# A change to a kernel

A Trainium2 kernel in raw Bass. Each change is traced through the code before it is run; then its result is given, and at the end why.

## The inputs

From the reference program:

~~~python
kernel_name = 'mk_lm_tower_d1_tok_ids1024_r4_f4419e'
~~~

The reference program's inputs, by name, type and shape:

~~~text
x: int32 [64, 128]
L0_tok_emb: float32 [8000, 256]
L0_tok_Wq: float32 [256, 256]
L0_tok_bq: float32 [256]
L0_tok_Wk: float32 [256, 256]
L0_tok_bk: float32 [256]
L0_tok_Wv: float32 [256, 256]
L0_tok_bv: float32 [256]
L0_tok_Wo: float32 [256, 256]
L0_tok_bo: float32 [256]
L0_attn_B_w: float32 [64, 256]
L0_attn_C_w: float32 [256, 64]
L0_attn_gate_w: float32 [256, 256]
L0_attn_gate_b: float32 [256]
L0_attn_log_decay: float32 [256]
L0_ffn_weight: float32 [256, 256]
~~~

## The kernel

This version passes the check below. Parts that the changes do not touch are left out, as marked.

~~~python
from contextlib import ExitStack
import concourse.bass as bass
from concourse import mybir
fp32 = mybir.dt.float32
f32r = mybir.dt.float32r
i32 = mybir.dt.int32
ALU = mybir.AluOpType
ACT = mybir.ActivationFunctionType
AX = mybir.AxisListType
BATCH, SEQ = 64, 128
VOCAB, D = 8000, 256
HEADS = 16
HD = D // HEADS
STATE = 64
P = 128
C = D // P
PAIRS = BATCH // 2
STEPS = 8
HPS = 4
HP = HEADS // 2
VW = 32
# ... lines 22 to 27 left out
def build(nc, x, emb, wqT, bq, wkT, bk, wvT, bv, woT, bo, b_w, c_wT, gate_wT, gate_b, log_decay, ffn_wT, out):
    ctx = ExitStack()
    with ctx:
        def sb(name, shape, dt=fp32):
            return ctx.enter_context(nc.sbuf_tensor(name, shape, dt))
        def bank(name):
            return ctx.enter_context(nc.psum_tensor(name, [P, 512], fp32))
        def sem(name):
            return ctx.enter_context(nc.semaphore(name))
        ident = sb("ident", [P, P])
        neg_half = sb("neg_half", [P, 2])
        raw = [sb(f"raw{i}", [P, C, D]) for i in range(3)]
        wk, wq, wv, wg, wo, ws = ([sb(f"{n}{part}", [P, C, D], f32r) for part in "hl"]
                                  for n in ("wk", "wq", "wv", "wg", "wo", "ws"))
        wf_sign = sb("wf_sign", [P, C, D], f32r)
        bw_sb, cw_sb = sb("bw_sb", [STATE, D]), sb("cw_sb", [STATE, D])
        bq_raw, bk_col, ld_col = (sb(n, [P, C]) for n in ("bq_raw", "bk_col", "ld_col"))
        bq_col = sb("bq_col", [P, C])
        e_ld, e_ld1, decay = sb("e_ld", [P, C]), sb("e_ld1", [P, C]), sb("decay", [P, C])
        powers = sb("powers", [P, C, SEQ])
        powers_tok = sb("powers_tok", [P, D])
        earlier_raw, earlier = sb("earlier_raw", [P, SEQ]), sb("earlier", [P, SEQ], f32r)
        ones_col = sb("ones_col", [P, 2])
        gb_row = sb("gb_row", [P, D])
        zero_col = sb("zero_col", [P, 1])
        bv_rows, bo_row = sb("bv_rows", [P, 2, D]), sb("bo_row", [P, D])
        x_raw = sb("x_raw", [BATCH, SEQ], i32)
        x_wrap, x_sum, x_clip = (sb(n, [BATCH, SEQ]) for n in ("x_wrap", "x_sum", "x_clip"))
# ... lines 56 to 63 stand in the diff
        v_wide = [sb(f"v_wide{p}", [P, 2, 2, VROW]) for p in range(2)]
        row_sum = [sb(f"row_sum{p}", [P, 2, HEADS]) for p in range(2)]
        neg_max = [sb(f"neg_max{p}", [P, HPS]) for p in range(2)]
        probs = [sb(f"probs{p}", [P, HPS, SEQ]) for p in range(2)]
        probsT = [[sb(f"probsT{p}{n}", [P, HPS, SEQ]) for n in range(2 if p < AHEAD else 1)] for p in range(STEPS)]
        inv_sum, inv_wide = sb("inv_sum", [P, 2, HALF, 2]), sb("inv_wide", [P, 2 * HEADS, HD])
        inv_rows, ctx_feat = sb("inv_rows", [P, C * 2 * SEQ]), sb("ctx_feat", [P, C, 2, SEQ])
        h0 = [sb(f"h0{p}", [P, 2, D]) for p in range(2)]
        h1 = sb("h1", [P, 2, D])
        stats1, stats2 = sb("stats1", [P, 2, 6]), sb("stats2", [P, 2, 6])
# ... lines 74 to 84 stand in the diff
        ps_c = bank("ps_c")
        g0, g1, g2, g3 = (bank(f"ps_g{i}") for i in range(4))
        stacked = [sem(f"stacked{p}") for p in range(2)]
        zeroed = sem("zeroed")
        raw_loaded = [sem(f"raw_loaded{i}") for i in range(3)]
        w_high, w_low = sem("w_high"), sem("w_low")
        w_loaded, small_loaded, x_loaded = sem("w_loaded"), sem("small_loaded"), sem("x_loaded")
        const_step, const_ready, ids_step, ids_fin = sem("const_step"), sem("const_ready"), sem("ids_step"), sem("ids_fin")
# ... lines 93 to 122 stand in the diff
        def exists(pair):
            return not isinstance(pair, int) or 0 <= pair < PAIRS
        def await_event(eng, semaphore, per, pair, nth):
            if exists(pair):
                eng.wait_ge(semaphore, pair * per + nth)
        def await_dma(eng, semaphore, pair, par):
            if exists(pair):
                eng.wait_ge(semaphore, pair * 8 + (16 - 8 * par))
        def await_stack(eng, pair, par):
            if exists(pair):
                eng.wait_ge(stacked[par], pair * 72 + (144 - 72 * par))
        def turns(eng, turn, ahead=()):
            for t in range(-2, 6):
                for at, prepare in ahead:
                    if t == at:
                        prepare()
                turn(t, t % 2)
# ... lines 140 to 146 stand in the diff
        @block.sync
# ... lines 148 to 154 stand in the diff
            sp.dma_start(cw_sb[:], c_wT).then_inc(w_loaded, 16)
            for i in range(3):
# ... lines 157 to 171 stand in the diff
                            for row in rows:
# ... lines 173 to 183 stand in the diff
        @block.gpsimd
        def _(pool):
            nc.gpsimd.memset(ident[:], 0.0).then_inc(const_step, 1)
            pool.wait_ge(const_step, 1)
            nc.gpsimd.affine_select(out=ident[:], in_=ident[:], compare_op=ALU.not_equal, fill=1.0, base=0,
# ... lines 189 to 199 left out
            def copy_ids(pair, par):
                if not exists(pair):
                    return
                for b in range(2):
                    await_dma(pool, gathered[par][b], pair - 2, par)
# ... lines 205 to 208 left out
            def gather(pair, par):
                if not exists(pair):
                    return
                for b in range(2):
# ... lines 213 to 254 stand in the diff
            turns(pool, turn)
        @block.scalar
        def _(act):
            for n, (dst, src) in enumerate(((bq_raw, bq), (bk_col, bk), (ld_col, log_decay))):
                act.dma_start(dst[:], src).then_inc(small_loaded, 16)
            for b in range(2):
                act.dma_start(bv_rows[:, b], bv.partition_broadcast(P)).then_inc(small_loaded, 16)
            act.dma_start(bo_row[:], bo.partition_broadcast(P)).then_inc(small_loaded, 16)
            act.dma_start(gb_row[:], gate_b.partition_broadcast(P)).then_inc(small_loaded, 16)
            def high_part(dst, src):
                nc.scalar.copy(dst[:], src[:]).then_inc(w_high, 1)
            for i, w in enumerate((wk, wq, wv)):
                act.wait_ge(raw_loaded[i], 16)
                if w is wq:
                    nc.scalar.mul(wq[0][:], raw[i][:], SCALE).then_inc(w_high, 1)
                else:
                    high_part(w[0], raw[i])
# ... lines 272 to 285 stand in the diff
                        await_event(act, dve_max, STEPS, t, s + 1)
                        p2, s2 = before(t, s, 2)
# ... lines 288 to 290 left out
                        for j in range(HPS):
                            at = s % 4 * HPS + j
                            taken = None if s in SUMMED else row_sum[par][:, s // 4, at:at + 1]
                            last = nc.scalar.activation(probs[s % 2][:, j], ps_s[s % 2][:, j * SEQ:j * SEQ + SEQ],
                                                        ACT.Exp, bias=neg_max[s % 2][:, j:j + 1], accum_out=taken)
                        last.then_inc(act_exp, 1)
                def move_probsT(s):
                    pair, st = before(t, s, 2)
                    if exists(pair):
                        await_event(act, pe_pT, STEPS, pair, st + 1)
                        await_event(act, pe_pv, 1, pair - (2 if st < AHEAD else 1), 1)
                        vp = par if s >= 2 else 1 - par
                        nc.scalar.copy(probsT[st][vp if st < AHEAD else 0][:], ps_t[:]).then_inc(act_pT, 1)
                def move_inverse(pair):
                    if exists(pair):
                        await_event(act, pe_inv, 1, pair, 1)
                        await_event(act, dve_ctx, 1, pair - 1, 1)
                        nc.scalar.copy(inv_rows[:], g2[:]).then_inc(act_inv, 1)
                def move_ctx(pair):
# ... lines 310 to 315 stand in the diff
                        await_event(act, filled, 1, pair, 1)
                        await_event(act, freed, 1, pair - 1, 1)
                        nc.scalar.copy(dst[:], src[:]).then_inc(done, 1)
                move_probsT(0)
                exponentials(0)
                move_probsT(1)
                exponentials(1)
                move_probsT(2)
                move_block(t + 1, xT[0], g3, pe_x, pe_v, act_x)
                exponentials(2)
# ... lines 326 to 358 stand in the diff
        def _(dve):
            nc.vector.memset(powers[:, :, 0:1], 0.5).then_inc(prep_step, 1)
            nc.vector.memset(zero_col[:], 0.0).then_inc(prep_step, 1)
            for par in range(2):
                nc.vector.memset(v_wide[par][:], 0.0).then_inc(prep_step, 1)
            dve.wait_ge(prep_step, 4)
            dve.wait_ge(x_loaded, 16)
            nc.vector.tensor_scalar(x_wrap[:], x_raw[:], 0.0, float(VOCAB), ALU.is_lt, ALU.mult).then_inc(ids_step, 1)
# ... lines 367 to 372 left out
            def low_part(part, src, n):
                dve.wait_ge(w_high, n)
                nc.vector.tensor_tensor(part[1][:], src, part[0][:].bitcast(fp32), ALU.subtract).then_inc(w_low, 1)
            low_part(wk, raw[0][:], 1)
            dve.wait_ge(w_high, 2)
            nc.vector.scalar_tensor_tensor(wq[1][:], raw[1][:], SCALE, wq[0][:].bitcast(fp32), ALU.mult,
# ... lines 379 to 385 stand in the diff
                nc.vector.reciprocal(decay[:], e_ld1[:]).then_inc(prep_step, 1)
                dve.wait_ge(prep_step, 6)
                for c in range(C):
# ... lines 389 to 407 stand in the diff
                        await_event(dve, pe_scores, STEPS, t, s + 1)
                        p2, s2 = before(t, s, 2)
                        await_event(dve, act_exp, STEPS, p2, s2 + 1)
                        nc.vector.tensor_reduce(neg_max[s % 2][:], ps_s[s % 2][:].rearrange("p (h k) -> p h k", h=HPS),
                                                axis=AX.X, op=ALU.max, negate=True).then_inc(dve_max, 1)
                def low_features(pair, parts, block, high_done, freed, done):
# ... lines 414 to 419 left out
                def norm_stats(pair, h, done_h, stats, done_st):
                    await_event(dve, done_h, 1, pair, 1)
                    for b in range(2):
                        nc.vector.bn_stats(stats[:, b], h[:, b]).then_inc(done_st, 1)
                def await_stats(pair, done_st, used):
                    await_event(dve, used, 1, pair - 1, 1)
                    await_event(dve, done_st, 2, pair, 2)
                def norm_moments(stats, mv, ve, done_mv, done_ve, pair):
                    for b in range(2):
                        nc.vector.bn_aggr(mv[:, b], stats[:, b]).then_inc(done_mv, 1)
                    await_event(dve, done_mv, 2, pair, 2)
                    nc.vector.tensor_scalar(ve[:], mv[:, :, 1], EPS, None, ALU.add).then_inc(done_ve, 1)
                def sums(s):
                    if exists(t):
                        await_event(dve, act_exp, STEPS, t, s + 1)
                        nc.vector.tensor_reduce(row_sum[par][:, s // 4, s % 4 * HPS:s % 4 * HPS + HPS], probs[s % 2][:],
                                                axis=AX.X, op=ALU.add).then_inc(dve_sum, 1)
# ... lines 437 to 450 left out
                def split_low(low, block, bias, high, high_done, done):
                    await_event(dve, high_done, C, t + 1, C)
                    await_stack(dve, t, par)
                    for c in range(C):
                        nc.vector.scalar_tensor_tensor(low[:, c], block[:, c * 256:c * 256 + 256], bias[:, c:c + 1],
                                                       high[:, c].bitcast(fp32), ALU.add,
                                                       ALU.subtract).then_inc(done, 1)
                maxima(0)
                if exists(t - 2):
                    await_event(dve, pe_o, 1, t - 2, 1)
                    nc.vector.tensor_tensor(h0[par][:], g2[:].rearrange("p (b d) -> p b d", b=2),
                                            bo_row[:].unsqueeze(1).to_broadcast([P, 2, D]),
# ... lines 463 to 484 stand in the diff
                if exists(t):
                    await_event(dve, pe_v, 1, t, 1)
                    await_event(dve, pe_pv, 1, t - 2, 1)
                    nc.vector.tensor_tensor(
                        v_wide[par][:, :, :, HD:VROW].rearrange("p b a (i w) -> p (b a) i w", w=VW)[:, :, :, 0:HD],
# ... lines 490 to 530 stand in the diff
        def _(pe):
            def mm(dst, lhsT, rhs, first=True, last=True):
                return nc.tensor.matmul(dst, lhsT, rhs, start=first, stop=last)
            pe.wait_ge(const_ready, 1)
            pe.wait_ge(ids_fin, 1)
            nc.tensor.transpose(ps_s[0][:, 0:BATCH], x_clip[:], ident[0:BATCH, 0:BATCH]).then_inc(ids_turned, 1)
            pe.wait_ge(w_loaded, 16 * 2)
            for c in range(C):
                last = mm(ps_c[:, c * D:c * D + D], bw_sb[:, c * P:c * P + P], cw_sb[:])
# ... lines 540 to 552 stand in the diff
            PARTS = ((0, 0), (0, 1), (1, 0))
            def feature_major(dst, weight, src, done):
                for c in range(C):
                    terms = [(k, w, x) for k in range(C) for w, x in PARTS]
                    for n, (k, w, x) in enumerate(terms):
                        last = mm(dst[:, c * 256:c * 256 + 256], weight[w][:, k, c * P:c * P + P],
                                  src[x][:, k].rearrange("p b s -> p (b s)"), n == 0, n == len(terms) - 1)
                last.then_inc(done, 1)
            def token_major(dst, weight, src, parts, done):
                for b in range(2):
                    at = dst[:, b * D:b * D + D]
                    terms = [(src[x][:, k, b], weight[w][:, k]) for k in range(C) for w, x in parts]
                    for n, (tokens, columns) in enumerate(terms):
                        last = mm(at, tokens, columns, n == 0, n == len(terms) - 1)
                last.then_inc(done, 1)
            def to_features(dst, src, done):
                for c in range(C):
                    for b in range(2):
                        at = (2 * c + b) * SEQ
                        last = nc.tensor.transpose(dst[:, at:at + SEQ], src(b)[:, c * P:c * P + P], ident[:])
                last.then_inc(done, 1)
            def turn(t, par):
# ... lines 575 to 611 left out
                def invert_rows(dst):
# ... lines 613 to 620 left out
                    last.then_inc(pe_inv, 1)
                def await_first(*events):
                    for semaphore, per, pair, nth in events:
                        if exists(pair):
                            await_event(pe, semaphore, per, pair, nth)
                            return
                def attention(s):
# ... lines 628 to 638 stand in the diff
                attention(2)
# ... lines 640 to 686 stand in the diff
    import concourse.bacc as bacc
    from concourse.bass_utils import run_bass_kernel_spmd
    def turned(w):
        return np.ascontiguousarray(np.asarray(w).T)
    def column(b):
        return turned(np.asarray(b).reshape(C, P))
# ... lines 693 to 710 left out
~~~

## The check

Each version is built for the chip and then run in the instruction-level simulator with its race detector on. The run must end, and the outputs must be finite and agree with the reference within bounds. A version can fail by a data race, a semaphore race, a deadlock, NaN or inf, wrong values, a read of memory that it has not written, or a refusal by the build. The simulator fills memory that was never written with NaN and refuses most reads of bytes that still belong to an earlier tile.

## Change 1, to the kernel above

~~~diff
--- before.py
+++ after.py
@@ -56,8 +56,8 @@
         tok_ids = sb("tok_ids", [P, BATCH], i32)
         id_col = [[sb(f"id_col{p}{b}", [P, 1], i32) for b in range(2)] for p in range(2)]
         x_emb = [[sb(f"x_emb{p}{b}", [P, D]) for b in range(2)] for p in range(2)]
-        xT, ctxT, xn1T, xn2T = ([sb(f"{n}{part}", [P, C, 2, SEQ], f32r) for part in "hl"]
-                                for n in ("xT", "ctxT", "xn1T", "xn2T"))
+        xT, ctxT, xn2T = ([sb(f"{n}{part}", [P, C, 2, SEQ], f32r) for part in "hl"]
+                                for n in ("xT", "ctxT", "xn2T"))
         k_high, k_low, q_high, q_low = (sb(n, [P, C, 2 * SEQ], f32r) for n in ("k_high", "k_low", "q_high", "q_low"))
         q_stack = [sb(f"q_stack{p}", [P, HP, 2 * SEQ], f32r) for p in range(2)]
         k_stack = [sb(f"k_stack{p}", [P, HP, 2, 2 * SEQ], f32r) for p in range(2)]
@@ -74,11 +74,15 @@
         mv1, mv2 = sb("mv1", [P, 2, 2]), sb("mv2", [P, 2, 2])
         ve1, ve2 = sb("ve1", [P, 2]), sb("ve2", [P, 2])
         rs1, rs2 = sb("rs1", [P, 2]), sb("rs2", [P, 2])
-        xn1, xn2 = sb("xn1", [P, 2, D]), sb("xn2", [P, 2, D])
+        xn2 = sb("xn2", [P, 2, D])
         gate_in, gate_tanh = sb("gate_in", [P, 2, D]), sb("gate_tanh", [P, 2, D])
-        state_in = sb("state_in", [P, 2, D])
+        state_mid, state_in = sb("state_mid", [P, 2, D]), sb("state_in", [P, 2, D])
+        gate_row, state_row = sb("gate_row", [P, D]), sb("state_row", [P, D])
+        gate_bias = sb("gate_bias", [P, 2, D])
+        row_mean = sb("row_mean", [P, C + 1])
         state_high, state_low = (sb(f"state_{n}", [P, 2, D], f32r) for n in ("high", "low"))
         gated = sb("gated", [P, 2, D])
+        wo_cent, bo_cent, wo_turned, bo_turned, ws_raw = xn2, gated[:, 0], gate_in, gate_tanh, state_mid
         y = [sb(f"y{p}", [P, 2, D]) for p in range(2)]
         ps_s = [bank(f"ps_s{p}") for p in range(2)]
         ps_t = bank("ps_t")
@@ -93,30 +97,31 @@
         ids_turned, ids_ready, wstate_mm, prep_step, prep_done = (sem("ids_turned"), sem("ids_ready"), sem("wstate_mm"),
                                                       sem("prep_step"), sem("prep_done"))
         exp_ld, act_prep, powers_made, powers_turned = sem("exp_ld"), sem("act_prep"), sem("powers_made"), sem("powers_turned")
+        means_made, wo_centred, ws_copied = sem("means_made"), sem("wo_centred"), sem("ws_copied")
+        wo_flipped, turned_copied, fold_made, rows_copied = (sem("wo_flipped"), sem("turned_copied"), sem("fold_made"),
+                                                            sem("rows_copied"))
         earlier_made, dve_gate = sem("earlier_made"), sem("dve_gate")
         col_copied, rs1_done, rs2_done = sem("col_copied"), sem("rs1_done"), sem("rs2_done")
         gathered = [[sem(f"gathered{p}{b}") for b in range(2)] for p in range(2)]
         stored = [sem(f"stored{p}") for p in range(2)]
         pe_x, pe_k, pe_q, pe_v = sem("pe_x"), sem("pe_k"), sem("pe_q"), sem("pe_v")
         pe_scores, pe_pT, pe_pv = sem("pe_scores"), sem("pe_pT"), sem("pe_pv")
-        pe_inv, pe_o, pe_xn1T = sem("pe_inv"), sem("pe_o"), sem("pe_xn1T")
+        pe_inv, pe_o = sem("pe_inv"), sem("pe_o")
         pe_gate, pe_state, pe_sums, pe_xn2T, pe_ffn = (sem("pe_gate"), sem("pe_state"), sem("pe_sums"),
                                                         sem("pe_xn2T"), sem("pe_ffn"))
         dve_sum = sem("dve_sum")
         act_x, act_exp, act_pT, act_inv = sem("act_x"), sem("act_exp"), sem("act_pT"), sem("act_inv")
-        act_ctxT, act_xn1T, act_tanh, act_xn2T = sem("act_ctxT"), sem("act_xn1T"), sem("act_tanh"), sem("act_xn2T")
+        act_ctxT, act_tanh, act_xn2T = sem("act_ctxT"), sem("act_tanh"), sem("act_xn2T")
         dve_max, dve_v, dve_inv, dve_ctx = (sem("dve_max"), sem("dve_v"), sem("dve_inv"),
                                                      sem("dve_ctx"))
-        dve_h0, dve_st1, dve_mv1, dve_ve1, pool_xn1 = (sem("dve_h0"), sem("dve_st1"), sem("dve_mv1"), sem("dve_ve1"),
-                                                      sem("pool_xn1"))
+        dve_h0, dve_st1, dve_mv1, dve_ve1 = (sem("dve_h0"), sem("dve_st1"), sem("dve_mv1"), sem("dve_ve1"))
         pool_h1, dve_st2, dve_mv2, dve_ve2, pool_xn2 = (sem("pool_h1"), sem("dve_st2"), sem("dve_mv2"), sem("dve_ve2"),
                                                       sem("pool_xn2"))
-        centred1, centred2 = sem("centred1"), sem("centred2")
+        centred2, dve_mid, bias_step, pool_bias = sem("centred2"), sem("dve_mid"), sem("bias_step"), sem("pool_bias")
         act_khi, act_qhi = sem("act_khi"), sem("act_qhi")
         dve_ctxlo = sem("dve_ctxlo")
         pool_inv = sem("pool_inv")
-        dve_klo, dve_qlo, dve_xlo, dve_xn1lo, dve_xn2lo = (sem("dve_klo"), sem("dve_qlo"), sem("dve_xlo"),
-                                                           sem("dve_xn1lo"), sem("dve_xn2lo"))
+        dve_klo, dve_qlo, dve_xlo, dve_xn2lo = sem("dve_klo"), sem("dve_qlo"), sem("dve_xlo"), sem("dve_xn2lo")
         state_highs, state_lows = sem("state_highs"), sem("state_lows")
         dve_in, dve_gated, dve_y = sem("dve_in"), sem("dve_gated"), sem("dve_y")
         block = ctx.enter_context(nc.Block())
@@ -140,7 +145,7 @@
             with eng.Fori(3, PAIRS // 2 - 1) as body:
                 turn(body * 2, 0)
                 turn(body * 2 + 1, 1)
-            for t in range(PAIRS - 2, PAIRS + 4):
+            for t in range(PAIRS - 2, PAIRS + 3):
                 turn(t, t % 2)
         def before(t, s, back):
             return (t, s - back) if s >= back else (t - 1, s - back + STEPS)
@@ -148,7 +153,7 @@
         def _(sp):
             sp.dma_start(x_raw[:], x).then_inc(x_loaded, 16)
             chunked = [w.rearrange("(c p) o -> p c o", p=P)
-                       for w in (wkT, wqT, wvT, gate_wT, ffn_wT, woT)]
+                       for w in (wkT, wqT, wvT, woT, gate_wT, ffn_wT)]
             for i in range(3):
                 sp.dma_start(raw[i][:], chunked[i]).then_inc(raw_loaded[i], 16)
             sp.dma_start(bw_sb[:], b_w).then_inc(w_loaded, 16)
@@ -157,15 +162,20 @@
                 sp.wait_ge(w_low, i + 1)
                 sp.dma_start(raw[i][:], chunked[3 + i]).then_inc(raw_loaded[i], 16)
             def turn(t, par):
-                if exists(t - 4):
-                    await_event(sp, dve_y, 1, t - 4, 1)
-                    dst = out.rearrange("(n b) p d -> n p b d", b=2)[t - 4]
-                    sp.dma_start(dst, y[par][:]).then_inc(stored[par], 16)
+                if exists(t - 3):
+                    await_event(sp, dve_y, 1, t - 3, 1)
+                    dst = out.rearrange("(n b) p d -> n p b d", b=2)[t - 3]
+                    sp.dma_start(dst, y[1 - par][:]).then_inc(stored[1 - par], 16)
                 if exists(t + 1):
                     nxt = 1 - par
                     if isinstance(t, int) and t < 1:
                         sp.wait_ge(zeroed, 2 * t + 4)
                     await_event(sp, pe_scores, STEPS, t - 1, STEPS)
+                    for half_done, src, rows in ((act_qhi, q_high, (0, 2)), (dve_qlo, q_low, (1,))):
+                        await_event(sp, half_done, C, t + 1, C)
+                        for row in rows:
+                            sp.dma_start(q_stack[nxt][row:P:4].bitcast(fp32),
+                                         src[:].bitcast(fp32)).then_inc(stacked[nxt], 16)
                     for half_done, src, rows in ((act_khi, k_high, (0, 1)), (dve_klo, k_low, (2,))):
                         await_event(sp, half_done, C, t + 1, C)
                         for a in range(2):
@@ -173,11 +183,6 @@
                                 at = slice(64 * a + row, 64 * a + 64, 4)
                                 sp.dma_start(k_stack[nxt][at, :, a].bitcast(fp32),
                                              src[64 * a:64 * a + 64].bitcast(fp32)).then_inc(stacked[nxt], 16)
-                    for half_done, src, rows in ((act_qhi, q_high, (0, 2)), (dve_qlo, q_low, (1,))):
-                        await_event(sp, half_done, C, t + 1, C)
-                        for row in rows:
-                            sp.dma_start(q_stack[nxt][row:P:4].bitcast(fp32),
-                                         src[:].bitcast(fp32)).then_inc(stacked[nxt], 16)
             turns(sp, turn)
             for par in range(2):
                 sp.wait_ge(stored[par], 16 * (PAIRS // 2))
@@ -213,42 +218,51 @@
                     nc.gpsimd.indirect_dma_start(
                         x_emb[par][b][:], None, emb,
                         bass.IndirectOffsetOnAxis(ap=id_col[par][b][:], axis=0)).then_inc(gathered[par][b], 16)
-            def normalise(pair, prev, h, mv, ve, rs, xn, freed, centred, rs_done, done):
-                await_event(pool, freed, 1, prev, 1)
-                nc.gpsimd.tensor_tensor(xn[:], h[:], mv[:, :, 0:1].to_broadcast([P, 2, D]),
-                                        ALU.subtract).then_inc(centred, 1)
+            def scale(pair, ve, rs, rs_done):
                 nc.gpsimd.tensor_tensor(rs[:], ve[:], neg_half[:], ALU.pow).then_inc(rs_done, 1)
-                await_event(pool, centred, 1, pair, 1)
-                await_event(pool, rs_done, 1, pair, 1)
-                nc.gpsimd.tensor_tensor(xn[:], xn[:], rs[:].unsqueeze(2).to_broadcast([P, 2, D]),
-                                        ALU.mult).then_inc(done, 1)
             def turn(t, par):
                 copy_ids(t + 2, par)
-                if exists(t - 3):
+                if exists(t - 2):
+                    await_event(pool, dve_ve1, 1, t - 2, 1)
                     await_event(pool, dve_in, 1, t - 3, 1)
-                    await_event(pool, pe_sums, 1, t - 4, 1)
-                    nc.gpsimd.tensor_tensor(state_high[:], state_in[:], ones_col[:].unsqueeze(2).to_broadcast([P, 2, D]),
-                                            ALU.mult).then_inc(state_highs, 1)
-                    await_event(pool, state_highs, 1, t - 3, 1)
-                    nc.gpsimd.tensor_tensor(state_low[:], state_in[:], state_high[:].bitcast(fp32),
-                                            ALU.subtract).then_inc(state_lows, 1)
+                    await_event(pool, dve_gate, 1, t - 3, 1)
+                    scale(t - 2, ve1, rs1, rs1_done)
                 gather(t + 2, par)
-                if exists(t - 2):
-                    await_event(pool, dve_ve1, 1, t - 2, 1)
-                    normalise(t - 2, t - 3, h0[par], mv1, ve1, rs1, xn1, pe_xn1T, centred1, rs1_done, pool_xn1)
-                if exists(t - 3):
-                    await_event(pool, dve_gated, 1, t - 3, 1)
-                    await_event(pool, dve_y, 1, t - 4, 1)
-                    nc.gpsimd.tensor_tensor(h1[:], gated[:], h0[1 - par][:], ALU.add).then_inc(pool_h1, 1)
                 if exists(t - 1):
                     await_event(pool, dve_inv, 1, t - 1, 1)
                     await_event(pool, pe_inv, 1, t - 2, 1)
                     nc.gpsimd.tensor_tensor(
                         inv_wide[:], inv_sum[:].rearrange("p b i a -> p (b i a)").unsqueeze(2).to_broadcast([P, 2 * HEADS, HD]),
                         ones_col[:, 0:1].unsqueeze(1).to_broadcast([P, 2 * HEADS, HD]), ALU.mult).then_inc(pool_inv, 1)
+                if exists(t - 2):
+                    await_event(pool, dve_in, 1, t - 2, 1)
+                    await_event(pool, pe_sums, 1, t - 3, 1)
+                    nc.gpsimd.tensor_tensor(state_high[:], state_in[:], ones_col[:].unsqueeze(2).to_broadcast([P, 2, D]),
+                                            ALU.mult).then_inc(state_highs, 1)
+                    await_event(pool, state_highs, 1, t - 2, 1)
+                    nc.gpsimd.tensor_tensor(state_low[:], state_in[:], state_high[:].bitcast(fp32),
+                                            ALU.subtract).then_inc(state_lows, 1)
+                if exists(t - 2):
+                    await_event(pool, rs1_done, 1, t - 2, 1)
+                    nc.gpsimd.tensor_tensor(gate_bias[:], gate_row[:].unsqueeze(1).to_broadcast([P, 2, D]),
+                                            rs1[:].unsqueeze(2).to_broadcast([P, 2, D]), ALU.mult).then_inc(bias_step, 1)
+                    await_event(pool, bias_step, 1, t - 2, 1)
+                    nc.gpsimd.tensor_tensor(gate_bias[:], gate_bias[:], gb_row[:].unsqueeze(1).to_broadcast([P, 2, D]),
+                                            ALU.add).then_inc(pool_bias, 1)
                 if exists(t - 3):
                     await_event(pool, dve_ve2, 1, t - 3, 1)
-                    normalise(t - 3, t - 4, h1, mv2, ve2, rs2, xn2, pe_xn2T, centred2, rs2_done, pool_xn2)
+                    await_event(pool, pe_xn2T, 1, t - 4, 1)
+                    nc.gpsimd.tensor_tensor(xn2[:], h1[:], mv2[:, :, 0:1].to_broadcast([P, 2, D]),
+                                            ALU.subtract).then_inc(centred2, 1)
+                    scale(t - 3, ve2, rs2, rs2_done)
+                    await_event(pool, centred2, 1, t - 3, 1)
+                    await_event(pool, rs2_done, 1, t - 3, 1)
+                    nc.gpsimd.tensor_tensor(xn2[:], xn2[:], rs2[:].unsqueeze(2).to_broadcast([P, 2, D]),
+                                            ALU.mult).then_inc(pool_xn2, 1)
+                if exists(t - 2):
+                    await_event(pool, dve_gated, 1, t - 2, 1)
+                    await_event(pool, dve_y, 1, t - 3, 1)
+                    nc.gpsimd.tensor_tensor(h1[:], gated[:], h0[par][:], ALU.add).then_inc(pool_h1, 1)
                 if isinstance(t, int) and t < 0:
                     nc.gpsimd.memset(k_stack[par][:].bitcast(fp32), 0.0).then_inc(zeroed, 1)
                     nc.gpsimd.memset(q_stack[par][:].bitcast(fp32), 0.0).then_inc(zeroed, 1)
@@ -272,14 +286,16 @@
             act.wait_ge(small_loaded, 112)
             nc.scalar.mul(bq_col[:], bq_raw[:], SCALE).then_inc(act_prep, 1)
             act.wait_ge(act_prep, 1)
+            act.wait_ge(wstate_mm, 1)
+            nc.scalar.copy(ws_raw[:].rearrange("p c o -> p (c o)"), ps_c[:]).then_inc(ws_copied, 1)
             def prepare():
                 nc.scalar.activation(e_ld[:], ld_col[:], ACT.Exp, scale=-1.0).then_inc(exp_ld, 1)
-                act.wait_ge(raw_loaded[0], 32)
-                high_part(wg[0], raw[0])
-                act.wait_ge(raw_loaded[2], 32)
-                high_part(wo[0], raw[2])
-                act.wait_ge(wstate_mm, 1)
-                high_part(ws[0], ps_c)
+                act.wait_ge(wo_flipped, 1)
+                nc.scalar.copy(wo_turned[:].rearrange("p k f -> p (k f)"), ps_c[:]).then_inc(turned_copied, 1)
+                high_part(wo[0], raw[0])
+                act.wait_ge(fold_made, 1)
+                high_part(wg[0], ps_c)
+                high_part(ws[0], g2)
             def turn(t, par):
                 def exponentials(s):
                     if exists(t):
@@ -310,6 +326,8 @@
                     if exists(pair):
                         await_event(act, dve_ctx, 1, pair, 1)
                         await_event(act, pe_o, 1, pair - 1, 1)
+                        await_event(act, pe_gate, 1, pair - 1, 1)
+                        await_event(act, pe_state, 1, pair - 1, 1)
                         nc.scalar.copy(ctxT[0][:], ctx_feat[:]).then_inc(act_ctxT, 1)
                 def move_block(pair, dst, src, filled, freed, done):
                     if exists(pair):
@@ -326,33 +344,32 @@
                 move_probsT(3)
                 exponentials(3)
                 if exists(t + 1):
+                    await_event(act, pe_q, 1, t + 1, 1)
+                    await_event(act, dve_qlo, C, t, C)
+                    for c in range(C):
+                        nc.scalar.activation(q_high[:, c], g0[:, c * 256:c * 256 + 256], ACT.Identity,
+                                             bias=bq_col[:, c:c + 1]).then_inc(act_qhi, 1)
+                move_probsT(4)
+                exponentials(4)
+                move_inverse(t - 1)
+                move_probsT(5)
+                if exists(t - 2):
+                    await_event(act, dve_gate, 1, t - 2, 1)
+                    await_event(act, dve_gated, 1, t - 3, 1)
+                    nc.scalar.activation(gate_tanh[:], gate_in[:], ACT.Tanh, scale=0.5).then_inc(act_tanh, 1)
+                if exists(t + 1):
                     await_event(act, pe_k, 1, t + 1, 1)
                     await_event(act, dve_klo, C, t, C)
                     await_stack(act, t, par)
                     for c in range(C):
                         nc.scalar.activation(k_high[:, c], g1[:, c * 256:c * 256 + 256], ACT.Identity,
                                              bias=bk_col[:, c:c + 1]).then_inc(act_khi, 1)
-                move_probsT(4)
-                move_block(t - 2, xn1T[0], g3, pe_xn1T, pe_state, act_xn1T)
-                exponentials(4)
-                move_inverse(t - 1)
-                move_probsT(5)
-                if exists(t + 1):
-                    await_event(act, pe_q, 1, t + 1, 1)
-                    await_event(act, dve_qlo, C, t, C)
-                    for c in range(C):
-                        nc.scalar.activation(q_high[:, c], g0[:, c * 256:c * 256 + 256], ACT.Identity,
-                                             bias=bq_col[:, c:c + 1]).then_inc(act_qhi, 1)
                 move_ctx(t - 1)
                 move_probsT(6)
                 exponentials(5)
                 exponentials(6)
                 move_block(t - 3, xn2T[0], g3, pe_xn2T, pe_ffn, act_xn2T)
                 move_probsT(7)
-                if exists(t - 2):
-                    await_event(act, dve_gate, 1, t - 2, 1)
-                    await_event(act, dve_gated, 1, t - 3, 1)
-                    nc.scalar.activation(gate_tanh[:], gate_in[:], ACT.Tanh, scale=0.5).then_inc(act_tanh, 1)
                 exponentials(7)
             turns(act, turn, ((0, prepare),))
         @block.vector
@@ -379,7 +396,19 @@
                                            ALU.subtract).then_inc(w_low, 1)
             low_part(wv, raw[2][:], 3)
             dve.wait_ge(act_prep, 1)
+            dve.wait_ge(raw_loaded[0], 32)
+            nc.vector.tensor_reduce(row_mean[:, 0:C], raw[0][:], axis=AX.X, op=ALU.add).then_inc(means_made, 1)
+            dve.wait_ge(small_loaded, 112)
+            nc.vector.tensor_reduce(row_mean[:, C:C + 1], bo_row[:], axis=AX.X, op=ALU.add).then_inc(means_made, 1)
+            dve.wait_ge(means_made, 2)
+            for c in range(C):
+                nc.vector.scalar_tensor_tensor(wo_cent[:, c], row_mean[:, c:c + 1].to_broadcast([P, D]), -1.0 / D,
+                                               raw[0][:, c], ALU.mult, ALU.add).then_inc(wo_centred, 1)
+            nc.vector.scalar_tensor_tensor(bo_cent, row_mean[:, C:C + 1].to_broadcast([P, D]), -1.0 / D, bo_row[:],
+                                           ALU.mult, ALU.add).then_inc(wo_centred, 1)
             def prepare():
+                dve.wait_ge(wo_flipped, 1)
+                nc.vector.tensor_copy(bo_turned[:, :, 0:P], ps_t[:, D:2 * D].rearrange("p (k f) -> p k f", k=C)).then_inc(turned_copied, 1)
                 dve.wait_ge(exp_ld, 1)
                 nc.vector.tensor_scalar(e_ld1[:], e_ld[:], 1.0, None, ALU.add).then_inc(prep_step, 1)
                 dve.wait_ge(prep_step, 5)
@@ -389,19 +418,22 @@
                     nc.vector.tensor_tensor_scan(powers[:, c, 1:SEQ], decay[:, c:c + 1].to_broadcast([P, SEQ - 1]),
                                                  zero_col[:].to_broadcast([P, SEQ - 1]), powers[:, c, 0:1],
                                                  ALU.mult, ALU.add).then_inc(powers_made, 1)
-                low_part(wg, raw[0][:], 4)
-                low_part(wo, raw[2][:], 5)
-                low_part(ws, ps_c[:].rearrange("p (c o) -> p c o", c=C), 6)
-                dve.wait_ge(raw_loaded[1], 32)
+                low_part(wo, raw[0][:], 4)
+                dve.wait_ge(raw_loaded[2], 32)
                 dve.wait_ge(w_low, 4)
-                nc.vector.tensor_scalar(raw[0][:], raw[1][:], 0.0, None, ALU.is_lt).then_inc(prep_step, 1)
+                nc.vector.tensor_scalar(raw[0][:], raw[2][:], 0.0, None, ALU.is_lt).then_inc(prep_step, 1)
                 dve.wait_ge(prep_step, 7)
-                nc.vector.scalar_tensor_tensor(wf_sign[:], raw[1][:], 0.0, raw[0][:], ALU.is_gt,
+                nc.vector.scalar_tensor_tensor(wf_sign[:], raw[2][:], 0.0, raw[0][:], ALU.is_gt,
                                                ALU.subtract).then_inc(prep_done, 1)
-                dve.wait_ge(small_loaded, 112)
+                dve.wait_ge(fold_made, 1)
+                nc.vector.tensor_copy(gate_row[:], g3[:, 0:D]).then_inc(rows_copied, 1)
+                nc.vector.tensor_copy(state_row[:], g3[:, D:2 * D]).then_inc(rows_copied, 1)
+                low_part(wg, ps_c[:].rearrange("p (c o) -> p c o", c=C), 5)
+                low_part(ws, g2[:].rearrange("p (c o) -> p c o", c=C), 6)
                 dve.wait_ge(powers_turned, 1)
                 nc.vector.tensor_copy(powers_tok[:], ps_t[:, 0:D]).then_inc(powers_made, 1)
                 dve.wait_ge(powers_made, 3)
+                dve.wait_ge(rows_copied, 2)
             def turn(t, par):
                 def maxima(s):
                     if exists(t):
@@ -463,22 +495,15 @@
                                             ALU.add).then_inc(dve_h0, 1)
                     norm_stats(t - 2, h0[par], dve_h0, stats1, dve_st1)
                 if exists(t - 2):
-                    await_stats(t - 2, dve_st1, pool_xn1)
+                    await_stats(t - 2, dve_st1, rs1_done)
                 maxima(1)
                 if exists(t - 2):
                     norm_moments(stats1, mv1, ve1, dve_mv1, dve_ve1, t - 2)
-                if exists(t - 4):
-                    await_event(dve, pe_ffn, 1, t - 4, 1)
-                    await_dma(dve, stored[par], t - 6, par)
-                    nc.vector.tensor_tensor(y[par][:].rearrange("p b d -> p (b d)"), g0[:],
-                                            h1[:].rearrange("p b d -> p (b d)"), ALU.add).then_inc(dve_y, 1)
+                if exists(t - 2):
+                    await_event(dve, pe_state, 1, t - 2, 1)
+                    nc.vector.tensor_tensor(state_mid[:], g0[:].rearrange("p (b d) -> p b d", b=2),
+                                            state_row[:].unsqueeze(1).to_broadcast([P, 2, D]), ALU.add).then_inc(dve_mid, 1)
                 maxima(2)
-                if exists(t - 3):
-                    await_event(dve, pe_sums, 1, t - 3, 1)
-                    await_event(dve, act_tanh, 1, t - 3, 1)
-                    nc.vector.scalar_tensor_tensor(gated[:], gate_tanh[:], 1.0,
-                                                   g0[:].rearrange("p (b d) -> p b d", b=2), ALU.add,
-                                                   ALU.mult).then_inc(dve_gated, 1)
                 low_features(t + 1, xT, g3, act_x, pe_v, dve_xlo)
                 invert_sums()
                 maxima(3)
@@ -490,41 +515,57 @@
                         g2[:].rearrange("p (n i w) -> p n i w", n=4, w=HD),
                         bv_rows[:].rearrange("p b (a i w) -> p (b a) i w", a=2, w=HD),
                         ALU.add).then_inc(dve_v, 1)
+                if exists(t - 2):
+                    await_event(dve, dve_mid, 1, t - 2, 1)
+                    await_event(dve, rs1_done, 1, t - 2, 1)
+                    await_event(dve, state_lows, 1, t - 3, 1)
+                    for b in range(2):
+                        last = nc.vector.scalar_tensor_tensor(state_in[:, b], state_mid[:, b], rs1[:, b:b + 1], powers_tok[:],
+                                                              ALU.mult, ALU.mult)
+                    last.then_inc(dve_in, 1)
+                if exists(t + 1):
+                    split_low(q_low, g0, bq_col, q_high, act_qhi, dve_qlo)
+                maxima(4)
+                normalise_context()
                 if exists(t - 3):
                     norm_stats(t - 3, h1, pool_h1, stats2, dve_st2)
-                maxima(4)
+                if exists(t - 3):
+                    await_stats(t - 3, dve_st2, pool_xn2)
+                sums(3)
+                if exists(t - 3):
+                    norm_moments(stats2, mv2, ve2, dve_mv2, dve_ve2, t - 3)
+                maxima(5)
+                if exists(t - 2):
+                    await_event(dve, pe_gate, 1, t - 2, 1)
+                    await_event(dve, pool_bias, 1, t - 2, 1)
+                    await_event(dve, act_tanh, 1, t - 3, 1)
+                    for b in range(2):
+                        last = nc.vector.scalar_tensor_tensor(gate_in[:, b], g1[:, b * D:b * D + D], rs1[:, b:b + 1],
+                                                              gate_bias[:, b], ALU.mult, ALU.add)
+                    last.then_inc(dve_gate, 1)
+                sums(4)
                 if exists(t + 1):
                     split_low(k_low, g1, bk_col, k_high, act_khi, dve_klo)
-                if exists(t - 3):
-                    await_stats(t - 3, dve_st2, pool_xn2)
-                low_features(t - 2, xn1T, g3, act_xn1T, pe_state, dve_xn1lo)
-                if exists(t - 3):
-                    norm_moments(stats2, mv2, ve2, dve_mv2, dve_ve2, t - 3)
-                sums(3)
-                normalise_context()
-                maxima(5)
-                if exists(t + 1):
-                    split_low(q_low, g0, bq_col, q_high, act_qhi, dve_qlo)
-                sums(4)
                 maxima(6)
                 if exists(t - 1):
                     await_event(dve, act_ctxT, 1, t - 1, 1)
-                    await_event(dve, pe_o, 1, t - 2, 1)
+                    await_event(dve, pe_gate, 1, t - 2, 1)
+                    await_event(dve, pe_state, 1, t - 2, 1)
                     nc.vector.tensor_tensor(ctxT[1][:], ctx_feat[:], ctxT[0][:].bitcast(fp32),
                                             ALU.subtract).then_inc(dve_ctxlo, 1)
+                if exists(t - 3):
+                    await_event(dve, pe_ffn, 1, t - 3, 1)
+                    await_dma(dve, stored[1 - par], t - 5, 1 - par)
+                    nc.vector.tensor_tensor(y[1 - par][:].rearrange("p b d -> p (b d)"), g0[:],
+                                            h1[:].rearrange("p b d -> p (b d)"), ALU.add).then_inc(dve_y, 1)
                 sums(5)
-                if exists(t - 2):
-                    await_event(dve, pe_gate, 1, t - 2, 1)
-                    await_event(dve, act_tanh, 1, t - 3, 1)
-                    nc.vector.tensor_tensor(gate_in[:], g1[:].rearrange("p (b d) -> p b d", b=2),
-                                            gb_row[:].unsqueeze(1).to_broadcast([P, 2, D]), ALU.add).then_inc(dve_gate, 1)
-                if exists(t - 2):
-                    await_event(dve, pe_state, 1, t - 2, 1)
-                    await_event(dve, state_lows, 1, t - 3, 1)
-                    nc.vector.tensor_tensor(state_in[:], g0[:].rearrange("p (b d) -> p b d", b=2),
-                                            powers_tok[:].unsqueeze(1).to_broadcast([P, 2, D]),
-                                            ALU.mult).then_inc(dve_in, 1)
                 maxima(7)
+                if exists(t - 2):
+                    await_event(dve, pe_sums, 1, t - 2, 1)
+                    await_event(dve, act_tanh, 1, t - 2, 1)
+                    nc.vector.scalar_tensor_tensor(gated[:], gate_tanh[:], 1.0,
+                                                   g0[:].rearrange("p (b d) -> p b d", b=2), ALU.add,
+                                                   ALU.mult).then_inc(dve_gated, 1)
                 low_features(t - 3, xn2T, g3, act_xn2T, pe_ffn, dve_xn2lo)
             turns(dve, turn, ((0, prepare),))
         @block.tensor
@@ -540,13 +581,30 @@
             last.then_inc(wstate_mm, 1)
             pe.wait_ge(ids_ready, 1)
             pe.wait_ge(w_low, 3)
-            def turn_powers():
+            def prepare():
+                pe.wait_ge(wo_centred, 3)
+                pe.wait_ge(ws_copied, 1)
+                for k in range(C):
+                    for c in range(C):
+                        at = (2 * k + c) * P
+                        nc.tensor.transpose(ps_c[:, at:at + P], wo_cent[:, c, k * P:k * P + P], ident[:])
+                    last = nc.tensor.transpose(ps_t[:, D + k * P:D + k * P + P], bo_cent[:, k * P:k * P + P], ident[:])
+                last.then_inc(wo_flipped, 1)
                 pe.wait_ge(powers_made, 2)
                 for c in range(C):
                     last = nc.tensor.transpose(ps_t[:, c * P:c * P + P], powers[:, c], ident[:])
                 last.then_inc(powers_turned, 1)
+                pe.wait_ge(turned_copied, 2)
+                pe.wait_ge(raw_loaded[1], 32)
+                pe.wait_ge(dve_xlo, 1)
+                for dst, row, src in ((ps_c, 0, raw[1]), (g2, D, ws_raw)):
+                    for c in range(C):
+                        for k in range(C):
+                            mm(dst[:, c * D:c * D + D], wo_turned[:, k, c * P:c * P + P], src[:, k], k == 0, k == C - 1)
+                    for k in range(C):
+                        last = mm(g3[:, row:row + D], bo_turned[:, k, 0:P], src[:, k], k == 0, k == C - 1)
+                last.then_inc(fold_made, 1)
             def await_prepared():
-                pe.wait_ge(w_low, 6)
                 pe.wait_ge(prep_done, 1)
                 pe.wait_ge(powers_made, 3)
                 pe.wait_ge(earlier_made, 3)
@@ -628,11 +686,15 @@
                     turn_probs(s)
                     scores(s)
                 attention(0)
-                if exists(t - 4):
-                    await_event(pe, dve_xn2lo, 1, t - 4, 1)
-                    await_first((dve_in, 1, t - 3, 1), (dve_gated, 1, t - 4, 1))
-                    token_major(g0, [wf_sign], xn2T, [(0, 0), (0, 1)], pe_ffn)
+                if exists(t - 2):
+                    await_first((dve_gated, 1, t - 3, 1), (dve_qlo, C, t, C))
+                    token_major(g0, ws, ctxT, PARTS, pe_state)
                 attention(1)
+                if exists(t - 2):
+                    await_first((dve_klo, C, t, C), (dve_gate, 1, t - 3, 1))
+                    token_major(g1, wg, ctxT, PARTS, pe_gate)
+                if isinstance(t, int) and t == 0:
+                    pe.wait_ge(w_low, 6)
                 if exists(t):
                     await_first((dve_h0, 1, t - 2, 1), (dve_v, 1, t - 1, 1))
                     token_major(g2, wv, xT, PARTS, pe_v)
@@ -640,47 +702,42 @@
                 if exists(t + 1):
                     for b in range(2):
                         await_dma(pe, gathered[1 - par][b], t + 1, 1 - par)
-                    await_first((dve_xn2lo, 1, t - 4, 1), (dve_xn1lo, 1, t - 3, 1), (dve_xlo, 1, t, 1))
+                    await_first((dve_xn2lo, 1, t - 4, 1), (dve_xlo, 1, t, 1))
                     to_features(g3, lambda b: x_emb[1 - par][b], pe_x)
-                if exists(t - 3):
-                    await_event(pe, state_lows, 1, t - 3, 1)
-                    await_event(pe, dve_y, 1, t - 4, 1)
-                    mm(g0[:], earlier[:], state_high[:].rearrange("p b d -> p (b d)"), True, False)
-                    mm(g0[:], earlier[:], state_low[:].rearrange("p b d -> p (b d)"), False, True).then_inc(pe_sums, 1)
                 context(t - 1, 1 - par)
                 attention(3)
                 if exists(t + 1):
                     await_event(pe, dve_xlo, 1, t + 1, 1)
-                    await_first((dve_gate, 1, t - 3, 1), (dve_klo, C, t, C))
-                    feature_major(g1, wk, xT, pe_k)
+                    await_first((dve_mid, 1, t - 2, 1), (dve_qlo, C, t, C))
+                    feature_major(g0, wq, xT, pe_q)
                 attention(4)
-                if exists(t - 2):
-                    await_event(pe, pool_xn1, 1, t - 2, 1)
-                    await_first((dve_xlo, 1, t + 1, 1), (dve_xn2lo, 1, t - 4, 1))
-                    to_features(g3, lambda b: xn1[:, b], pe_xn1T)
                 if exists(t - 1):
                     await_first((dve_v, 1, t, 1), (dve_h0, 1, t - 2, 1))
                     invert_rows(g2)
+                attention(5)
                 if exists(t + 1):
-                    await_first((dve_gated, 1, t - 3, 1), (dve_in, 1, t - 3, 1), (dve_qlo, C, t, C))
-                    feature_major(g0, wq, xT, pe_q)
-                attention(5)
-                if exists(t - 2):
-                    await_event(pe, dve_xn1lo, 1, t - 2, 1)
-                    await_first((dve_klo, C, t + 1, C), (dve_gate, 1, t - 3, 1))
-                    token_major(g1, wg, xn1T, PARTS, pe_gate)
-                attention(6)
-                if exists(t - 2):
-                    await_first((dve_qlo, C, t + 1, C), (dve_gated, 1, t - 3, 1))
-                    token_major(g0, ws, xn1T, PARTS, pe_state)
+                    await_event(pe, dve_xlo, 1, t + 1, 1)
+                    await_first((dve_gate, 1, t - 2, 1), (dve_klo, C, t, C))
+                    feature_major(g1, wk, xT, pe_k)
                 if exists(t - 3):
                     await_event(pe, pool_xn2, 1, t - 3, 1)
+                    await_first((dve_xlo, 1, t + 1, 1), (dve_xn2lo, 1, t - 4, 1))
                     to_features(g3, lambda b: xn2[:, b], pe_xn2T)
+                attention(6)
+                if exists(t - 3):
+                    await_event(pe, dve_xn2lo, 1, t - 3, 1)
+                    await_first((dve_qlo, C, t + 1, C), (dve_mid, 1, t - 2, 1), (dve_gated, 1, t - 3, 1))
+                    token_major(g0, [wf_sign], xn2T, [(0, 0), (0, 1)], pe_ffn)
                 attention(7)
+                if exists(t - 2):
+                    await_event(pe, state_lows, 1, t - 2, 1)
+                    await_first((dve_y, 1, t - 3, 1), (dve_qlo, C, t + 1, C), (dve_mid, 1, t - 2, 1))
+                    mm(g0[:], earlier[:], state_high[:].rearrange("p b d -> p (b d)"), True, False)
+                    mm(g0[:], earlier[:], state_low[:].rearrange("p b d -> p (b d)"), False, True).then_inc(pe_sums, 1)
                 if exists(t - 1):
                     await_event(pe, dve_ctxlo, 1, t - 1, 1)
                     token_major(g2, wo, ctxT, PARTS, pe_o)
-            turns(pe, turn, ((0, turn_powers), (1, await_prepared)))
+            turns(pe, turn, ((0, prepare), (1, await_prepared)))
 def kernel(x, L0_tok_emb, L0_tok_Wq, L0_tok_bq, L0_tok_Wk, L0_tok_bk, L0_tok_Wv, L0_tok_bv, L0_tok_Wo, L0_tok_bo,
            L0_attn_B_w, L0_attn_C_w, L0_attn_gate_w, L0_attn_gate_b, L0_attn_log_decay, L0_ffn_weight):
     import numpy as np
~~~

### Trace

1. Hunks in order.
- Buffers: xn1T and xn1 go; state_mid, gate_row, state_row, gate_bias and row_mean arrive. wo_cent, bo_cent, wo_turned, bo_turned and ws_raw alias xn2, gated, gate_in, gate_tanh and state_mid.
- Semaphores: the xn1 set is dropped; means_made, wo_centred, ws_copied, wo_flipped, turned_copied, fold_made, rows_copied, dve_mid, bias_step and pool_bias are added.
- turns: the tail ends at PAIRS + 3.
- sync: raw reload order is woT, gate_wT, ffn_wT; the store moves to pair t-3 and y[1 - par]; q stacks go before k stacks.
- gpsimd: rs1 early, state split for t-2, gate_bias, xn2 inline, h1 for t-2 last.
- scalar: new prepare; q_high moves before k_high; tanh earlier; xn1T move gone; ctxT waits on pe_gate and pe_state.
- vector: weight centring, new prepare, state_mid, state_in, gate_in with rs1, y for t-3, gated for t-2.
- tensor: the fold through ps_c, g2, g3 and ps_t; state and gate from ctxT; the ffn moves to late in turn t for t-3; sums for t-2.

2. Prelude counts. w_high and w_low now run wk, wq, wv, wo, wg, ws = 1 to 6, and `low_part(wo, raw[0][:], 4)`, wg 5, ws 6 match the order of the scalar copies. small_loaded gets 7 transfers, 112. prep_step is 4 memsets, e_ld1 5, decay 6, sign 7. wo_centred is C + 1 = 3, matching `pe.wait_ge(wo_centred, 3)`. These agree.

3. Does the fold read anything unwritten? raw[0] holds woT after raw_loaded[0] >= 32, awaited by vector; scalar's high_part(wo[0], raw[0]) follows wo_flipped, which follows wo_centred. raw[1] has `pe.wait_ge(raw_loaded[1], 32)`. ws_raw is copied before ws_copied. gate_in and gate_tanh as wo_turned and bo_turned are covered by `pe.wait_ge(turned_copied, 2)`. Every operand has a writer.

4. Fold algebra. ps_c columns (2k + c)·128 hold wo_cent block c, k turned, so wo_turned[:, k, c·P:] is [o in k, i in c]; contracting with src[:, k] gives rows i in c of woT @ src. Row centring removes the mean over the outputs, and bo is treated likewise, so the LayerNorm becomes a factor rs1. The formula holds.

5. PSUM during the fold. Does the vector copy of ps_t[:, D:2 * D] collide with the tensor transposes of powers into the same bank? Tensor first waits powers_made 2, which the scans signal after that copy on the in-order vector queue. g3 is protected before the fold by `pe.wait_ge(dve_xlo, 1)`. Its next write, x(1) in turn 0, sits behind `pe.wait_ge(w_low, 6)`, and vector copies both rows before low parts 5 and 6. ps_c and g2 are read by scalar first, then by vector after w_high. No open pair here.

6. Scalar's q_high write lost the await_stack that formerly preceded it in the k block. For t >= 0 scalar has by then run exponentials(3) of pair t, behind dve_max and pe_scores of t. Whether scores awaits the stacks is in lines left out; that point stays unsettled but looks covered.

7. Steady state, bank g0 on tensor in turn t: state(t-2), q(t+1), ffn(t-3), sums(t-2). q waits dve_mid(t-2); ffn waits dve_qlo(t+1); sums waits dve_y(t-3); the next state waits dve_gated. The bank's reuse is ordered. ctxT is rewritten only after pe_gate and pe_state of t-2, both issued early in turn t, so that buffer is ordered too.

8. Do those waits have an acyclic order across the queues? y is new at t-3, so its chain needs walking. Vector in turn t, after ctxlo:
`await_event(dve, pe_ffn, 1, t - 3, 1)`, then y with `.then_inc(dve_y, 1)`, then sums(5), maxima(7), gated(t-2), and finally, unchanged,
`low_features(t - 3, xn2T, g3, act_xn2T, pe_ffn, dve_xn2lo)`.
Tensor in the same turn, after attention(6):
`await_event(pe, dve_xn2lo, 1, t - 3, 1)`, then `token_major(g0, [wf_sign], xn2T, [(0, 0), (0, 1)], pe_ffn)`.

9. Turn 3 by hand, pair 0. Vector stops at pe_ffn >= 0·1 + 1 = 1. The only increment of pe_ffn is the ffn token_major, not run before turn 3 because of `if exists(t - 3)`. Tensor reaches it and waits dve_xn2lo >= 1. The only printed call that passes dve_xn2lo as its done semaphore is low_features(t - 3, ...), first live in turn 3 and placed on the vector queue after the stopped y. So vector waits for tensor and tensor for vector.

10. Could an earlier value satisfy either wait? Both semaphores stand at 0: in turns -2 to 2, t - 3 is negative, so exists is false and neither producer runs. before.py had y at t-4 with the ffn at the start of the next turn, so low_features at the end of turn t fed turn t + 1. Here ffn and y were brought into turn t but the split was left at the end. The Trainium skill's PSUM page states that the VectorE queue is strict FIFO, so the later low_features cannot pass the held wait.

11. A second loop on the same spot: gated(t-2) waits pe_sums(t-2), and tensor issues sums after the ffn, awaiting dve_y(t-3). It sits behind the same cycle and would also keep vector from the split.

12. Does anything stop the run sooner, in turns 0 to 2? Turn 2 is the first with pair 0 in the t-2 blocks. dve_ve1 lets gpsimd write rs1; dve_mid, rs1_done and state_lows(-1, skipped) let state_in go; gpsimd then makes state_high and state_low, then gate_bias; pe_gate and pool_bias let gate_in go; tanh follows; sums(0) needs state_lows(0), with dve_y(-1) skipped; gated(0) follows, and h1(0) ends gpsimd's turn. In turn 3, stats2 wait on pool_h1(0), already issued in turn 2. xn2(0) is made, turned into g3 and copied by scalar. All of it advances to the cycle.

13. Forecast: the cycle of steps 8 to 10 is certain on every schedule, in turn 3, between the vector y(0) and the tensor ffn(0). The unseen stack wait of step 6 is only a possibility. The run should be expected to hang.

Verdict before the run: it deadlocks (chance of passing: 3 in 100).

### Result

The version deadlocked.

~~~text
DeadlockException: Deadlock detected!
simulate(): machine quiescent with 7 timeline(s) still parked — deadlock:
  Core 0: DVE waits for PE, PE waits for DVE.
  The program has branches, so an instruction said to be still to come may never run.
  Core 0: DVE is stuck at I-2142 (TensorTensor, kernel.py:559): pe_ffn (Sem155) is 0 and must be >= 1. PE I-3664 (Matmult, kernel.py:574) would add 1, but comes 8 instructions after I-3656, where PE is stuck; 9 more instructions would add to it.
  Core 0: PE is stuck at I-3656 (EventSemaphore, just before kernel.py:574): dve_xn2lo (Sem188) is 0 and must be >= 1. DVE I-2152 (TensorTensor, kernel.py:449) would add 1, but comes 6 instructions after I-2142, where DVE is stuck; 9 more instructions would add to it.
  Core 0: ACT is stuck at I-1096 (EventSemaphore, just before kernel.py:319): pe_pT (Sem147) is 29 and must be >= 30. PE I-3670 (Matmult, kernel.py:651) would add 1, but comes 13 instructions after I-3656, where PE is stuck; 50 more instructions would add to it.
  Core 0: SP is stuck at I-121 (DMACopy, kernel.py:168): dve_y (Sem193) is 0 and must be >= 1. DVE I-2142 (TensorTensor, kernel.py:559) would add 1, but DVE is stuck at it; 9 more instructions would add to it.
  Core 0: PL is stuck at I-395 (EventSemaphore, just before kernel.py:265): dve_gated (Sem192) is 1 and must be >= 2. DVE I-2150 (TensorScalarPtr, kernel.py:566) would add 1, but comes 5 instructions after I-2142, where DVE is stuck; 8 more instructions would add to it.
~~~

## Trying a fix

Step 9 found this cycle: DVE I-2142, the y addition, needs pe_ffn (0) >= 1, while PE, stuck at I-3656, needs dve_xn2lo (0) >= 1 from DVE I-2152. The xn2 low split must precede the y wait; the ffn needs both parts.

~~~diff
--- before.py
+++ after.py
@@ -554,4 +554,5 @@
                     nc.vector.tensor_tensor(ctxT[1][:], ctx_feat[:], ctxT[0][:].bitcast(fp32),
                                             ALU.subtract).then_inc(dve_ctxlo, 1)
+                low_features(t - 3, xn2T, g3, act_xn2T, pe_ffn, dve_xn2lo)
                 if exists(t - 3):
                     await_event(dve, pe_ffn, 1, t - 3, 1)
@@ -567,5 +568,4 @@
                                                    g0[:].rearrange("p (b d) -> p b d", b=2), ALU.add,
                                                    ALU.mult).then_inc(dve_gated, 1)
-                low_features(t - 3, xn2T, g3, act_xn2T, pe_ffn, dve_xn2lo)
             turns(dve, turn, ((0, prepare),))
         @block.tensor
~~~

The split follows maxima(6), so scalar can pass exponentials(6) and move xn2T first; the message shows ACT already beyond that move. Tensor then runs the ffn, vector y, and sums unblock gated. Counts and buffers stay unchanged. The remaining risk is a race or wrong value hidden by the hang, above all q_high rewritten without its own stack wait, which likely rests on the left-out waits before the scores. Chance of passing: 85 in 100.

The patched version passed the check.

The pass confirms that the move breaks the cycle and that no other hang, reported race or wrong value lay behind it; the patched version was not run on a chip. It cures the fault by reordering one vector call. The split now stands ahead of y, sums(5), maxima(7) and gated, but vector was already held there for the ffn that needs it, so no part of the change is given up. Leaving q_high without its own stack wait was guessed safe from left-out lines; the race detector reported no race in this build.

## Why change 1 failed

An in-order queue must issue the producer of an operand before an instruction that waits for that operand's consumer. This comes from the code's waits and from the Trainium skill's PSUM page: the VectorE queue is strict FIFO. Before the change the split also stood last, but the ffn and y of that pair ran in the next turn, so vector had issued the split before it came to the wait for that ffn. A chip would hang too; both counts stay at 0 on any schedule.

The trace in hindsight. Steps 8 to 10 decided it, and the message confirms the engines, both zero counts and the turn: ACT's wait for pe_pT 30 is 3·8 + 6, pair 3. Step 11's second loop, through gated and pe_sums, is real; the patched version lacks it, since low_features precedes gated there. Step 6 rested on left-out lines. The patched version keeps q_high without its own await_stack and the race detector reported nothing, so the order there is likely supplied through the scores. Step 12 is borne out: dve_gated stood at 1, so turn 2 finished gated(0).

To carry over. When a change pulls a consumer and its follow-up into the same loop turn, check on each in-order queue that the producer of every operand is issued before the instruction that waits for that consumer, and walk the first turn in which the block is live.
